# A change to a kernel

A Trainium2 kernel in Tile for eight cores. Each change is traced through the code before it is run; then its result is given, and at the end why.

## The inputs

From the reference program:

~~~python
kernel_name = 'mk_recurrent_d1_jaxref_r4_f56dfe'
_drawn_inputs = setup_float32
def setup_float32(seed: int=0):
    np.random.seed(seed)
    _w = jnp.asarray
    def _L0_attn_setup():
        import jax, jax.numpy as jnp
        import numpy as np
        HEADS = 16
        key = jax.random.key(0)
        ks = jax.random.split(key, 5)
        B, T, D = (2, 512, 512)
        s = 0.02
        return {'x': jax.random.normal(ks[0], (B, T, D), dtype=jnp.float32), 'Wq': jax.random.normal(ks[1], (D, D), dtype=jnp.float32) * s, 'Wk': jax.random.normal(ks[2], (D, D), dtype=jnp.float32) * s, 'Wv': jax.random.normal(ks[3], (D, D), dtype=jnp.float32) * s, 'Wo': jax.random.normal(ks[4], (D, D), dtype=jnp.float32) * s}
    _L0_attn_in = _L0_attn_setup()
    def _L0_ffn_setup():
        import jax, jax.numpy as jnp
        import numpy as np
        LN_EPS = 1e-05
        Q_EPS = 1e-05
        def ternary_quantize(w):
            scale = jnp.mean(jnp.abs(w))
            return jnp.clip(jnp.round(w / (scale + Q_EPS)), -1.0, 1.0)
        def layernorm(x, gamma, beta):
            mu = jnp.mean(x, axis=-1, keepdims=True)
            var = jnp.mean(jnp.square(x - mu), axis=-1, keepdims=True)
            return (x - mu) * jax.lax.rsqrt(var + LN_EPS) * gamma + beta
        key = jax.random.key(0)
        k_x, k_w = jax.random.split(key)
        B, S, D_IN, D_OUT = (4, 512, 512, 512)
        x = jax.random.normal(k_x, (B, S, D_IN), dtype=jnp.float32)
        std = np.sqrt(2.0 / D_OUT).astype(np.float32)
        weight = jax.random.normal(k_w, (D_OUT, D_IN), dtype=jnp.float32) * std
        bias = jnp.zeros((D_OUT,), dtype=jnp.float32)
        ln_gamma = jnp.ones((D_IN,), dtype=jnp.float32)
        ln_beta = jnp.zeros((D_IN,), dtype=jnp.float32)
        return {'x': x, 'weight': weight, 'bias': bias, 'ln_gamma': ln_gamma, 'ln_beta': ln_beta}
    _L0_ffn_in = _L0_ffn_setup()
    _d = {'L0_attn_x': _L0_attn_in['x'], 'L0_attn_Wq': _L0_attn_in['Wq'], 'L0_attn_Wk': _L0_attn_in['Wk'], 'L0_attn_Wv': _L0_attn_in['Wv'], 'L0_attn_Wo': _L0_attn_in['Wo'], 'L0_ffn_weight': _L0_ffn_in['weight'], 'L0_ffn_bias': _L0_ffn_in['bias'], 'L0_ffn_ln_gamma': _L0_ffn_in['ln_gamma'], 'L0_ffn_ln_beta': _L0_ffn_in['ln_beta']}
    _x0 = _d['L0_attn_x']
    _d['L0_attn_x'] = jax.random.normal(jax.random.fold_in(jax.random.key(0), 1), (2, 2048, 512), dtype=_x0.dtype)
    del _x0
    return _d
def setup_float32(seed=0):
    import zlib
    import numpy as np
    out = dict(_drawn_inputs(seed))
    spreads = {'L0_ffn_bias': (0.0, 0.8), 'L0_ffn_ln_gamma': (1.0, 0.6), 'L0_ffn_ln_beta': (0.0, 0.8)}
    factors = {'L0_attn_Wq': 8.0, 'L0_attn_Wk': 8.0}
    for name, (base, spread) in spreads.items():
        noise = np.random.default_rng([zlib.crc32(name.encode()), seed]).standard_normal(out[name].shape)
        drawn = base * np.exp(spread * noise) if base else spread * noise
        out[name] = jnp.asarray(drawn.astype(out[name].dtype))
    for name, factor in factors.items():
        out[name] = (out[name] * factor).astype(out[name].dtype)
    return out
def setup_inputs():
    return {k: jnp.asarray(v).astype(jnp.bfloat16) for k, v in setup_float32(0).items()}
~~~

## The kernel

This version passes the check below.

~~~python
from concourse import bass, mybir
from concourse.replica_groups import get_cc_xor_peer_info
ACT = mybir.ActivationFunctionType
OP = mybir.AluOpType
BF = mybir.dt.bfloat16
F32 = mybir.dt.float32
ENG = mybir.EngineType
N_CORES = 8
GROUPS = [list(range(N_CORES))]
T = 2048
D = 512
P = 128
NT = T // P
DH = 32
CW = 48
VW = 4 * CW
SCALE = 1.0 / (T ** 0.5)
EPS = 1e-5
CHUNKS = [(0, 256), (256, 512), (768, 512), (1280, 512), (1792, 256)]
OWN_TILES = [[0, 4], [1], [2], [3]]
ACT_EVAC = (0, 1)
BG = 0.42
DIRECT = (3, 4)
def input_shard_spec():
    eight = ("core_a", "core_b", "hbm")
    return {
        "L0_attn_x": ("core_a", None, None),
        "L0_attn_Wq": (None, eight),
        "L0_attn_Wk": (None, eight),
        "L0_attn_Wv": (None, eight),
    }
def kernel(tc, ins, outs):
    nc = tc.nc
    x, out = ins["L0_attn_x"], outs[0]
    pid = nc.sync.partition_id()
    grp = nc.sync.snap(pid % 4)
    with (
        tc.sbuf_pool(name="const", bufs=1) as cst,
        tc.sbuf_pool(name="data", bufs=1) as dat,
        tc.sbuf_pool(name="work", bufs=2) as wrk,
        tc.sbuf_pool(name="probs", bufs=12) as prb,
        tc.sbuf_pool(name="hold", bufs=3) as hld,
        tc.psum_pool(name="ps_s", bufs=2) as ps_s,
        tc.psum_pool(name="ps_a", bufs=1) as ps_a,
        tc.psum_pool(name="ps_m", bufs=2) as ps_m,
    ):
        def bank(shape, dt, name):
            return ps_m.tile(shape, dt, name=name, tag="bank")
        def evac(on_act, dst, src):
            if on_act:
                nc.scalar.copy(dst, src)
            else:
                nc.vector.tensor_copy(dst, src)
        def own_of(i):
            k = next(k for k, m in enumerate(OWN_TILES) if i in m)
            r0 = sum(CHUNKS[m][1] // 4 for m in OWN_TILES[k] if m < i)
            return k, r0, CHUNKS[i][1] // 4
        xown = [dat.tile([P, D], BF, name=f"xown{k}") for k in range(4)]
        ends = x[:, :, :].rearrange("o (q r) d -> (o q) r d", r=256)[0:8:7, bass.ds(grp * 64, 64), :]
        nc.sync.dma_start(out=xown[0][:], in_=ends)
        for i in (1, 2, 3):
            t0, w = CHUNKS[i]
            src = x[0:1, t0:t0 + w, :][:, bass.ds(grp * P, P), :].rearrange("o p d -> (o p) d")
            nc.sync.dma_start(out=xown[i][:], in_=src)
        wsb = {}
        for name in ("Wk", "Wq", "Wv"):
            w = cst.tile([P, 4, 64], BF, name=f"w_{name}")
            nc.scalar.dma_start(out=w[:], in_=ins[f"L0_attn_{name}"][:, :].rearrange("(k p) c -> p k c", p=P))
            wsb[name] = w
        fw = cst.tile([P, 4, D], BF, name="fw")
        nc.sync.dma_start(out=fw[:], in_=ins["L0_ffn_weight"][:, :].rearrange("(k p) c -> p k c", p=P))
        wo = cst.tile([P, 4, D], BF, name="wo")
        gb = cst.tile([8, P], BF, name="gb")
        brow = cst.tile([1, D], BF, name="brow")
        def late_loads():
            nc.sync.dma_start(out=gb[0:4, :], in_=ins["L0_ffn_ln_gamma"][:].rearrange("(k p) -> k p", p=P))
            nc.sync.dma_start(out=gb[4:8, :], in_=ins["L0_ffn_ln_beta"][:].rearrange("(k p) -> k p", p=P))
            nc.sync.dma_start(out=brow[:], in_=ins["L0_ffn_bias"][:].rearrange("(o d) -> o d", o=1))
            nc.sync.dma_start(out=wo[:], in_=ins["L0_attn_Wo"][:, :].rearrange("(k p) c -> p k c", p=P))
        half = cst.tile([P, 4], F32, name="half")
        nc.gpsimd.memset(half[:], -0.5)
        idn = cst.tile([P, P], BF, name="idn")
        nc.gpsimd.memset(idn[:], 1.0)
        nc.gpsimd.affine_select(out=idn[:], in_=idn[:], pattern=[[-1, P]], base=0, channel_multiplier=1,
                                compare_op=OP.is_equal, fill=0.0)
        ones = cst.tile([1, P], BF, name="ones")
        nc.vector.memset(ones[:], 1.0)
        warm = cst.tile([1, 1], F32, name="warm")
        nc.scalar.activation(warm[:], half[0:1, 0:1], ACT.Exp)
        V = cst.tile([P, NT, VW], BF, name="V")
        fil = cst.tile([P, D], BF, name="fil")
        nc.vector.memset(fil[:], 0.0)
        hm = cst.tile([P, 2], F32, name="hm")
        nc.gpsimd.memset(hm[:], 0.0)
        for h in range(2):
            for b in range(2):
                nc.gpsimd.memset(hm[64 * b + 32 * h:64 * b + 32 * h + 32, h:h + 1], 1.0)
        ones_f = cst.tile([P, P], F32, name="ones_f")
        hot = cst.tile([P, 80], BF, name="hot")
        ind = cst.tile([64, NT], BF, name="ind")
        def late_constants():
            nc.gpsimd.memset(V[:].rearrange("p j (c e) -> p (j c) e", e=CW)[:, :, DH:CW], 1.0)
            nc.gpsimd.memset(ones_f[:], 1.0)
            nc.gpsimd.memset(hot[:], 0.0)
            nc.gpsimd.memset(hot[:, 15:48:32], 1.0)
            nc.gpsimd.memset(ind[:], 1.0)
            for m in (0, 32):
                d = ind[m:m + 32, :]
                nc.gpsimd.affine_select(out=d, in_=d, pattern=[[-1, NT]], base=-1, channel_multiplier=1,
                                        compare_op=OP.is_ge, fill=0.0)
        def spin(n):
            ps = bank([P, D], F32, "spin")
            for _ in range(n):
                nc.tensor.matmul(ps[:], lhsT=fil[:, 0:P], rhs=fil[:], start=True, stop=True)
        stt = [cst.tile([P, 6], F32, name=f"st{k}") for k in range(4)]
        mv = [cst.tile([P, 2], F32, name=f"mv{k}") for k in range(4)]
        rs = [cst.tile([P, 1], F32, name=f"rs{k}") for k in range(4)]
        xn = [dat.tile([P, D], BF, name=f"xn{k}") for k in range(4)]
        xoT = [dat.tile([P, 4, P], BF, name=f"xoT{k}") for k in range(4)]
        def stats(k):
            nc.vector.bn_stats(stt[k][:], xown[k][:])
            nc.vector.bn_aggr(mv[k][:], stt[k][:])
            nc.vector.tensor_scalar_add(rs[k][:], mv[k][:, 1:2], EPS)
            nc.gpsimd.tensor_tensor(rs[k][:], rs[k][:], half[:, 0:1], op=OP.pow)
        def norm(k):
            nc.vector.tensor_scalar(xn[k][:], xown[k][:], mv[k][:, 0:1], rs[k][:, 0:1], OP.subtract, OP.mult)
        def tr_own(k):
            tp = bank([P, 4, P], BF, "tp")
            for d in range(4):
                nc.tensor.transpose(tp[:, d, :], xn[k][:, d * P:(d + 1) * P], idn[:])
            yield 0.3
            evac(True, xoT[k][:], tp[:])
        def send(dst, src, **pattern):
            cc, sems = link
            sem = sems.pop(0)
            inc = cc.remote_dma_broadcast_einops(dst, src, remote_sem=sem, **pattern)
            cc.wait_inc(sem, inc, acquire=[dst])
        def gather(got, rows):
            cc, sems = link
            sem = sems.pop(0)
            for arm in tc.SwitchCoreId([ENG.Pool], n=128):
                rank = arm.logical % N_CORES
                to = [get_cc_xor_peer_info(arm.logical ^ rank ^ r, r, node_id_4=arm.node_id_4) for r in range(N_CORES)]
                if rank:
                    cc.remote_dma(got[rows, rank, :], got[rows, 0, :], remote_sem=sem, pid=to[rank].peer_pid,
                                  routing_id=to[rank].peer_routing_id, dma_engine_mask=to[rank].peer_dma_mask)
                else:
                    total = sum(bin(to[r].peer_dma_mask).count("1") for r in range(1, N_CORES))
                    cc.wait_inc(sem, total, acquire=[got[rows, :, :]])
        xg = [dat.tile([P, N_CORES, 4, w // 4], BF, name=f"xg{i}") for i, (t0, w) in enumerate(CHUNKS)]
        def share(i):
            k, r0, n = own_of(i)
            send(xg[i][:], xoT[k][:, :, r0:r0 + n], repeat="R p k f -> S p R k f")
        qT, kT = {}, {}
        def proj_kq(i, name):
            t0, w = CHUNKS[i]
            ps = bank([P, 4, w // 4], F32, "proj")
            for k in range(4):
                for b in range(2):
                    nc.tensor.matmul(ps[64 * b:64 * b + 64, :, :], lhsT=wsb[name][:, k, :],
                                     rhs=xg[i][:, 4 * b:4 * b + 4, k, :], start=k == 0, stop=k == 3,
                                     tile_position=(0, 64 * b), skip_group_check=True)
                yield w * 0.00055
            src = ps[:].rearrange("p g f -> p (g f)")
            if name == "Wk":
                kT[i] = dat.tile([P, w], BF, name=f"k{i}")
                evac(i in ACT_EVAC, kT[i][:], src)
            else:
                qT[i] = [dat.tile([P, w], BF, name=f"q{i}{h}") for h in range(2)]
                for h in range(2):
                    if h == 0 and i in ACT_EVAC:
                        nc.scalar.activation(qT[i][h][:], src, ACT.Copy, scale=hm[:, h:h + 1])
                    else:
                        nc.vector.tensor_scalar(qT[i][h][:], src, hm[:, h:h + 1], None, OP.mult)
        def proj_v(i, part=0):
            t0, w = CHUNKS[i]
            n = w // 4
            per = P // n
            ps = bank([P, 2, 2, 64], F32, "vps")
            for a in range(2):
                for b in range(2):
                    for k in range(4):
                        for u in range(per):
                            g = (2 * part + a) * per + u
                            nc.tensor.matmul(ps[u * n:(u + 1) * n, a, b, :], lhsT=xg[i][:, 4 * b + g, k, :],
                                             rhs=wsb["Wv"][:, k, :], start=k == 0, stop=k == 3,
                                             tile_position=(0, u * n), skip_group_check=True)
                    yield 0.16
            j = t0 // P + 2 * part
            dst = V[:, j:j + 2, :].rearrange("p j (c e) -> p (j c) e", e=CW)[:, :, 0:DH]
            nc.vector.tensor_scalar_mul(dst, ps[:].rearrange("p a b (h e) -> p (a b h) e", e=DH), 0.5)
        def key_tile(j):
            for i, (t0, w) in enumerate(CHUNKS):
                if t0 <= j * P < t0 + w:
                    return i, (j * P - t0) // P
        mine = [dat.tile([P, 2, w], BF, name=f"mine{i}") for i, (t0, w) in enumerate(CHUNKS)]
        acc, probs, held, onorm = {}, {}, {}, {}
        def make_bins(i):
            t0, w = CHUNKS[i]
            segs = [(j, max(0, j * P - t0), w - max(0, j * P - t0)) for j in range((t0 + w) // P)]
            first = segs[:1]
            diag = [s for s in segs[1:] if s[0] * P >= t0]
            full = [s for s in segs[1:] if s[0] * P < t0]
            bins = []
            for s in first + diag + full:
                for b in bins:
                    if sum(q[2] for q in b) + s[2] <= 512:
                        b.append(s)
                        break
                else:
                    bins.append([s])
            return bins
        BINS = [make_bins(i) for i in range(len(CHUNKS))]
        def scores(i, q, h):
            t0, w = CHUNKS[i]
            b = BINS[i][q]
            sc = ps_s.tile([P, 2, 512], F32, name="sc")
            at = 0
            for (j, off, n) in b:
                kp, ka = key_tile(j)
                for c in range(2):
                    r = slice(64 * c, 64 * c + 64)
                    nc.tensor.matmul(sc[:, c, at:at + n], lhsT=kT[kp][r, ka * P:(ka + 1) * P],
                                     rhs=qT[i][h][r, off:off + n], start=True, stop=True, tile_position=(64 * c, 0))
                at += n
            pt = prb.tile([P, 2, 512], BF, name="pt")
            nc.scalar.activation(pt[:, :, 0:at], sc[:, :, 0:at], ACT.Exp, scale=SCALE)
            at = 0
            for (j, off, n) in b:
                if j * P >= t0:
                    d = pt[:, :, at:at + P]
                    nc.gpsimd.affine_select(out=d, in_=d, pattern=[[0, 2], [1, P]], base=0,
                                            channel_multiplier=-1, compare_op=OP.is_ge, fill=1.0)
                at += n
            probs[i, q, h] = pt
        def masked(dst, i, a, start):
            j = CHUNKS[i][0] // P + a
            nc.tensor.matmul(dst, lhsT=ind[:, j:j + 1].broadcast_to([64, P]), rhs=vtot[:], start=start, stop=True,
                             skip_group_check=True)
        def values(i, q, h):
            t0, w = CHUNKS[i]
            b = BINS[i][q]
            nb = w // 256
            first = q == 0 and h == 0
            last = q == len(BINS[i]) - 1 and h == 1
            if first:
                acc[i] = ps_a.tile([P, 2, 512], F32, name="acc")
            pt = probs.pop((i, q, h))
            if last and i in DIRECT:
                for a in range(w // P):
                    masked(acc[i][:, a // 2, (a % 2) * VW:(a % 2 + 1) * VW], i, a, False)
            fresh = set(range(nb)) if first else set()
            at = 0
            for z, (j, off, n) in enumerate(b):
                for bt in range(2):
                    c = 2 * bt + h
                    for a in range(off // P, w // P):
                        c0 = (a % 2) * VW + c * CW
                        s0 = at + a * P - off
                        nc.tensor.matmul(acc[i][:, a // 2, c0:c0 + CW], lhsT=pt[:, bt, s0:s0 + P],
                                         rhs=V[:, j, c * CW:(c + 1) * CW], start=a // 2 in fresh,
                                         stop=last and z == len(b) - 1, skip_group_check=True)
                        fresh.discard(a // 2)
                at += n
            if last:
                if i in DIRECT:
                    normalise(i, acc.pop(i)[:, 0:nb, 0:2 * VW])
                else:
                    hd = hld.tile([P, 2, 2 * VW], F32, name="held")
                    nc.vector.tensor_copy(hd[:, 0:nb, :], acc.pop(i)[:, 0:nb, 0:2 * VW])
                    held[i] = hd
        def add_masked(i):
            nb = CHUNKS[i][1] // 256
            h = held.pop(i)
            for z in range(nb):
                ps = bank([P, 2 * VW], F32, "mps")
                for a in range(2):
                    masked(ps[:, a * VW:(a + 1) * VW], i, 2 * z + a, True)
                yield 0.2
                nc.vector.tensor_tensor(h[:, z, :], h[:, z, :], ps[:], OP.add)
            normalise(i, h[:, 0:nb, :])
        def normalise(i, src):
            t0, w = CHUNKS[i]
            nb = w // 256
            s = src.rearrange("p z (c e) -> p z c e", e=CW)
            rec = wrk.tile([P, 2, 8], F32, name="rec")
            nc.vector.reciprocal(rec[:, 0:nb, :].unsqueeze(3), s[:, :, :, DH:DH + 1])
            o = wrk.tile([P, 4, 2, 2, 64], BF, name="o")
            for z in range(nb):
                ot = o[:, 2 * z:2 * z + 2, :, :, :].rearrange("p a b u e -> p (a b) u e")
                nc.vector.tensor_tensor(ot[:, :, 0, :].rearrange("p c (h e) -> p c h e", e=DH),
                                        s[:, z, :, 0:DH].rearrange("p (c h) e -> p c h e", h=2),
                                        rec[:, z, :].rearrange("p (c h) -> p c h", h=2).unsqueeze(3)
                                        .broadcast_to([P, 4, 2, DH]), OP.mult)
            oo = o[:, 0:w // P, :, :, :].rearrange("p a b u e -> p (a b) u e")
            nc.vector.tensor_copy(oo[:, :, 1, :], oo[:, :, 0, :])
            onorm[i] = o
        recvs = [dat.tile([P, N_CORES, w // 4], BF, name=f"recv{i}") for i, (t0, w) in enumerate(CHUNKS)]
        gots = [dat.tile([P, N_CORES, D], BF, name=f"got{k}") for k in range(4)]
        def swap(i):
            t0, w = CHUNKS[i]
            n = w // 4
            o = onorm.pop(i)
            tp = bank([P, 2, w], BF, "tp")
            for a in range(w // P):
                for b in range(2):
                    nc.tensor.transpose(tp[:, b, a * P:(a + 1) * P], o[:, a, b, :, :].rearrange("p u e -> p (u e)"), idn[:])
                yield 0.16
            nc.vector.tensor_copy(mine[i][:], tp[:])
            send(recvs[i][:], mine[i][:].rearrange("p b (g f) -> p (b g) f", f=n), rearrange="R p S f -> S p R f")
        vtot = cst.tile([64, VW], BF, name="vtot")
        def tile_sums():
            ps = bank([64, VW], F32, "vs")
            for j in range(NT):
                nc.tensor.matmul(ps[:], lhsT=hot[:, 15 - j:79 - j], rhs=V[:, j, :], start=j == 0, stop=j == NT - 1)
                if j % 4 == 3:
                    yield 0.4
            nc.vector.tensor_copy(vtot[:], ps[:])
            nc.vector.tensor_tensor(vtot[32:64, :], ps[32:64, :], vtot[32:64, :], OP.subtract)
        wqT = cst.tile([P, 4, D], BF, name="wqT")
        wgT = cst.tile([P, 4, D], BF, name="wgT")
        gbT = cst.tile([P, 8], F32, name="gbT")
        betaB = cst.tile([P, 4, P], BF, name="betaB")
        bias2 = cst.tile([P, D], F32, name="bias2")
        wqn = cst.tile([P, 4, D], BF, name="wqn")
        tot = cst.tile([P, 1], F32, name="tot")
        cc2 = cst.tile([P, 4], F32, name="cc2")
        fwf = fw[:].rearrange("p k c -> p (k c)")
        def weight_sum():
            nc.scalar.activation(wqn[:].rearrange("p k c -> p (k c)"), fwf, ACT.Abs, accum_out=tot[:])
        def quantize():
            ps = bank([P, 1], F32, "totp")
            nc.tensor.matmul(ps[:], lhsT=ones_f[:], rhs=tot[:], start=True, stop=True)
            thr = cst.tile([P, 2], F32, name="thr")
            c = 0.5 / (D * D)
            nc.vector.tensor_scalar(thr[:, 0:1], ps[:], c, 0.5 * EPS, OP.mult, OP.add)
            nc.vector.tensor_scalar(thr[:, 1:2], ps[:], -c, -0.5 * EPS, OP.mult, OP.add)
            lo = cst.tile([P, 4 * D], BF, name="lo")
            nc.vector.tensor_scalar(lo[:], fwf, thr[:, 1:2], None, OP.is_lt)
            wqf = wqn[:].rearrange("p k c -> p (k c)")
            nc.vector.tensor_scalar(wqf, fwf, thr[:, 0:1], None, OP.is_gt)
            nc.vector.tensor_tensor(wqf, wqf, lo[:], OP.subtract)
        def gate_terms():
            tg = bank([P, 8], BF, "tg")
            nc.tensor.transpose(tg[:], gb[:], idn[0:8, 0:8])
            yield 0.1
            nc.vector.tensor_copy(gbT[:], tg[:])
            nc.vector.tensor_copy(betaB[:], gbT[:, 4:8].unsqueeze(2).broadcast_to([P, 4, P]))
            den = cst.tile([P, 4], F32, name="den2")
            for k in range(4):
                nc.vector.tensor_scalar(den[:, k:k + 1], mv[k][:, 1:2], 1.0 + EPS, EPS * EPS, OP.mult, OP.add)
            nc.vector.reciprocal(den[:], den[:])
            for k in range(4):
                nc.vector.scalar_tensor_tensor(cc2[:, k:k + 1], mv[k][:, 1:2], EPS, den[:, k:k + 1],
                                               op0=OP.add, op1=OP.mult)
            root = cst.tile([P, 4], F32, name="root")
            nc.gpsimd.memset(root[:], 0.5)
            nc.gpsimd.tensor_tensor(cc2[:], cc2[:], root[:], op=OP.pow)
        def quant_tr(k0):
            tp = bank([P, 2, D], BF, "tp")
            for k in range(2):
                for a in range(4):
                    nc.tensor.transpose(tp[:, k, a * P:(a + 1) * P], wqn[:, a, (k0 + k) * P:(k0 + k + 1) * P], idn[:])
                yield 0.3
            nc.vector.tensor_copy(wqT[:, k0:k0 + 2, :], tp[:])
        def gate_bias():
            ps = bank([P, D], F32, "bps")
            nc.tensor.matmul(ps[:], lhsT=ones[:], rhs=brow[:], start=True, stop=False)
            for k in range(4):
                nc.tensor.matmul(ps[:], lhsT=betaB[:, k, :], rhs=wqT[:, k, :], start=False, stop=k == 3)
                yield 0.27
            nc.vector.tensor_copy(bias2[:], ps[:])
            for k in range(4):
                nc.vector.tensor_scalar(wgT[:, k, :], wqT[:, k, :], gbT[:, k:k + 1], None, OP.mult)
        gate = [cst.tile([P, D], F32, name=f"gate{k}") for k in range(4)]
        def make_gate(a):
            ps = bank([P, D], F32, "hps")
            for k in range(4):
                nc.tensor.matmul(ps[:], lhsT=xoT[a][:, k, :], rhs=wgT[:, k, :], start=k == 0, stop=k == 3)
                yield 0.27
            h = wrk.tile([P, D], F32, name="h")
            nc.vector.scalar_tensor_tensor(h[:], ps[:], cc2[:, a:a + 1], bias2[:], op0=OP.mult, op1=OP.add)
            th = wrk.tile([P, D], F32, name="th")
            nc.scalar.activation(th[:], h[:], ACT.Tanh, scale=0.5)
            nc.vector.scalar_tensor_tensor(gate[a][:], th[:], 1.0, h[:], op0=OP.add, op1=OP.mult)
        def deliver(i):
            t0, w = CHUNKS[i]
            own, r0, n = own_of(i)
            rows = slice(r0, r0 + n)
            recv, got = recvs[i], gots[own]
            ps = [bank([P, D], F32, "ops") for u in range(2)]
            for k in range(4):
                for u in range(2):
                    r = slice(64 * u, 64 * u + 64)
                    nc.tensor.matmul(ps[u][rows, :], lhsT=recv[r, 2 * k + u, :], rhs=wo[r, k, :], start=k == 0,
                                     stop=k == 3, tile_position=(64 * u, r0), skip_group_check=True)
                yield 0.27
            sg = wrk.tile([P, D], F32, name="sg")
            nc.vector.tensor_copy(sg[rows, :], ps[0][rows, :])
            nc.vector.tensor_tensor(sg[rows, :], ps[1][rows, :], sg[rows, :], OP.add)
            nc.vector.tensor_tensor(sg[rows, :], sg[rows, :], gate[own][rows, :], OP.mult)
            nc.vector.tensor_tensor(got[rows, 0, :], sg[rows, :], xown[own][rows, :], OP.add)
            gather(got, rows)
            for b in range(2):
                dst = out[b, t0:t0 + w, :].rearrange("(g i) d -> i g d", g=4)
                nc.sync.dma_start(out=dst, in_=got[rows, 4 * b:4 * b + 4, :])
        order = [(i, q) for i in range(len(CHUNKS)) for q in range(len(BINS[i]))]
        u0 = [2 * order.index((i, 0)) for i in range(len(CHUNKS))]
        tasks, done, state = [], set(), {"now": 0, "budget": 0.0, "cur": None}
        def task(name, at, f, *a):
            tasks.append((name, at, f, a))
        def call(f):
            f()
            return iter(())
        def step():
            if state["cur"] is None:
                for t in tasks:
                    if t[1] <= state["now"]:
                        tasks.remove(t)
                        state["cur"] = (t[0], t[2](*t[3]))
                        break
                else:
                    return False
            name, gen = state["cur"]
            try:
                state["budget"] -= next(gen)
            except StopIteration:
                done.add(name)
                state["cur"] = None
                return False
            return True
        def background():
            state["budget"] = min(state["budget"] + BG, BG)
            while state["budget"] > 0 and step():
                pass
        def finished(*names):
            for n in names:
                while n not in done:
                    if state["cur"] is None:
                        t = next(t for t in tasks if t[0] == n)
                        tasks.remove(t)
                        state["cur"] = (t[0], t[2](*t[3]))
                    step()
                if state["cur"] and state["cur"][0] == n:
                    state["cur"] = None
        def run(*gens):
            for g in gens:
                for _ in g:
                    pass
        task("v1", 2, proj_v, 1, 0)
        task("v1b", 2, proj_v, 1, 1)
        task("k2", 3, proj_kq, 2, "Wk")
        task("q2", 3, proj_kq, 2, "Wq")
        task("v2", 3, proj_v, 2, 0)
        task("v2b", 3, proj_v, 2, 1)
        task("qa", 3, quant_tr, 0)
        task("qb", 3, quant_tr, 2)
        task("k3", u0[2] + 2, proj_kq, 3, "Wk")
        task("q3", u0[2] + 2, proj_kq, 3, "Wq")
        task("v3", u0[2] + 2, proj_v, 3, 0)
        task("v3b", u0[2] + 2, proj_v, 3, 1)
        task("gt", u0[2] + 2, gate_terms)
        task("gb", u0[2] + 4, gate_bias)
        task("g0", u0[2] + 2, make_gate, 0)
        task("v4", u0[2] + 9, proj_v, 4)
        task("sums", u0[3], tile_sums)
        task("m0", u0[3] + 2, add_masked, 0)
        task("m1", u0[3] + 3, add_masked, 1)
        task("k4", u0[3] + 4, proj_kq, 4, "Wk")
        task("s0", u0[3] + 6, swap, 0)
        task("m2", u0[3] + 7, add_masked, 2)
        task("s1", u0[3] + 7, swap, 1)
        task("g1", u0[3] + 8, make_gate, 1)
        task("s2", u0[3] + 9, swap, 2)
        task("q4", u0[3] + 9, proj_kq, 4, "Wq")
        task("d0", u0[3] + 12, deliver, 0)
        task("g2", u0[3] + 12, make_gate, 2)
        task("d1", u0[3] + 14, deliver, 1)
        task("g3", u0[3] + 14, make_gate, 3)
        task("d2", u0[3] + 18, deliver, 2)
        task("s3", u0[4] + 6, swap, 3)
        task("d3", u0[4] + 11, deliver, 3)
        blank = [gots[k][:, r, :] for k in range(4) for r in range(1, N_CORES)]
        queue = []
        def drain(keep):
            for _ in range(2):
                if len(queue) <= keep:
                    return
                i, q, h = queue[0]
                if (q, h) == (0, 0):
                    if i and len(queue) < keep + 3 and state["now"] < 2 * len(order):
                        return
                if i and q == 0 and h == 0:
                    finished(*(n for n in (f"v{i}", f"v{i}b") if any(t[0] == n for t in tasks) or
                               state["cur"] and state["cur"][0] == n))
                if i in DIRECT and q == len(BINS[i]) - 1:
                    finished("sums")
                values(*queue.pop(0))
        link = [None, None]
        shared = [t[:] for t in (*xg, *recvs, *gots)]
        with (
            tc.manual_schedule(engines={ENG.PE, ENG.DVE, ENG.Activation, ENG.Pool}),
            tc.collective(replica_groups=GROUPS, shared_outs=shared, sems=15) as cc,
        ):
            link[:] = cc, list(cc.sems)
            late_constants()
            spin(14)
            stats(0)
            stats(1)
            norm(0)
            run(tr_own(0))
            share(0)
            norm(1)
            run(tr_own(1))
            share(1)
            spin(7)
            weight_sum()
            stats(2)
            stats(3)
            norm(2)
            norm(3)
            run(proj_kq(0, "Wk"), proj_kq(0, "Wq"))
            run(tr_own(2))
            share(2)
            late_loads()
            for z, (i, q) in enumerate(order):
                for h in range(2):
                    state["now"] = 2 * z + h
                    if q == 0 and h == 0 and i > 1:
                        finished(f"k{i}", f"q{i}")
                    scores(i, q, h)
                    queue.append((i, q, h))
                    background()
                    if blank and i == 2 and q > 3:
                        for _ in range(3):
                            if blank:
                                nc.gpsimd.memset(blank.pop(), 0.0)
                    if z == 0 and h == 1:
                        run(tr_own(3))
                        share(3)
                        share(4)
                        run(proj_v(0), proj_kq(1, "Wk"), proj_kq(1, "Wq"))
                        quantize()
                    drain(4)
            state["now"] += 1
            finished(*(t[0] for t in list(tasks)))
            while queue:
                drain(0)
            run(swap(4), deliver(4))
~~~

## The check

Each version is built for the chip and then run in the instruction-level simulator with its race detector on. The run must end, and the outputs must be finite and agree with the reference within bounds. A version can fail by a data race, a semaphore race, a deadlock, NaN or inf, wrong values, a read of memory that it has not written, or a refusal by the build. The simulator fills memory that was never written with NaN and refuses most reads of bytes that still belong to an earlier tile. Tile gives a tile its slot at its first write; tiles of one tag take their slots in the order in which the code first writes them, while other ready work may be reordered; a deadlock over slots is found when the kernel is built.

## Change 1, to the kernel above

~~~diff
--- before.py
+++ after.py
@@ -62,13 +62,13 @@
             t0, w = CHUNKS[i]
             src = x[0:1, t0:t0 + w, :][:, bass.ds(grp * P, P), :].rearrange("o p d -> (o p) d")
             nc.sync.dma_start(out=xown[i][:], in_=src)
+        fw = cst.tile([P, 4, D], BF, name="fw")
+        nc.scalar.dma_start(out=fw[:], in_=ins["L0_ffn_weight"][:, :].rearrange("(k p) c -> p k c", p=P))
         wsb = {}
         for name in ("Wk", "Wq", "Wv"):
             w = cst.tile([P, 4, 64], BF, name=f"w_{name}")
             nc.scalar.dma_start(out=w[:], in_=ins[f"L0_attn_{name}"][:, :].rearrange("(k p) c -> p k c", p=P))
             wsb[name] = w
-        fw = cst.tile([P, 4, D], BF, name="fw")
-        nc.sync.dma_start(out=fw[:], in_=ins["L0_ffn_weight"][:, :].rearrange("(k p) c -> p k c", p=P))
         wo = cst.tile([P, 4, D], BF, name="wo")
         gb = cst.tile([8, P], BF, name="gb")
         brow = cst.tile([1, D], BF, name="brow")
@@ -235,6 +235,7 @@
             probs[i, q, h] = pt
         def masked(dst, i, a, start):
             j = CHUNKS[i][0] // P + a
+            dst = dst.rearrange("p (c e) -> p c e", e=CW)[:, :, 0:DH + 1]
             nc.tensor.matmul(dst, lhsT=ind[:, j:j + 1].broadcast_to([64, P]), rhs=vtot[:], start=start, stop=True,
                              skip_group_check=True)
         def values(i, q, h):
@@ -277,7 +278,9 @@
                 for a in range(2):
                     masked(ps[:, a * VW:(a + 1) * VW], i, 2 * z + a, True)
                 yield 0.2
-                nc.vector.tensor_tensor(h[:, z, :], h[:, z, :], ps[:], OP.add)
+                hz = h[:, z, :].rearrange("p (c e) -> p c e", e=CW)[:, :, 0:DH + 1]
+                mz = ps[:].rearrange("p (c e) -> p c e", e=CW)[:, :, 0:DH + 1]
+                nc.vector.tensor_tensor(hz, hz, mz, OP.add)
             normalise(i, h[:, 0:nb, :])
         def normalise(i, src):
             t0, w = CHUNKS[i]
@@ -308,15 +311,16 @@
                 yield 0.16
             nc.vector.tensor_copy(mine[i][:], tp[:])
             send(recvs[i][:], mine[i][:].rearrange("p b (g f) -> p (b g) f", f=n), rearrange="R p S f -> S p R f")
-        vtot = cst.tile([64, VW], BF, name="vtot")
+        vtot = cst.tile([64, 4, DH + 1], BF, name="vtot")
         def tile_sums():
-            ps = bank([64, VW], F32, "vs")
+            ps = bank([64, 4, DH + 1], F32, "vs")
             for j in range(NT):
-                nc.tensor.matmul(ps[:], lhsT=hot[:, 15 - j:79 - j], rhs=V[:, j, :], start=j == 0, stop=j == NT - 1)
+                nc.tensor.matmul(ps[:], lhsT=hot[:, 15 - j:79 - j], rhs=V[:, j, :].rearrange("p (c e) -> p c e", e=CW)[:, :, 0:DH + 1],
+                                 start=j == 0, stop=j == NT - 1)
                 if j % 4 == 3:
                     yield 0.4
             nc.vector.tensor_copy(vtot[:], ps[:])
-            nc.vector.tensor_tensor(vtot[32:64, :], ps[32:64, :], vtot[32:64, :], OP.subtract)
+            nc.vector.tensor_tensor(vtot[32:64, :, :], ps[32:64, :, :], vtot[32:64, :, :], OP.subtract)
         wqT = cst.tile([P, 4, D], BF, name="wqT")
         wgT = cst.tile([P, 4, D], BF, name="wgT")
         gbT = cst.tile([P, 8], F32, name="gbT")
@@ -453,31 +457,26 @@
         task("q2", 3, proj_kq, 2, "Wq")
         task("v2", 3, proj_v, 2, 0)
         task("v2b", 3, proj_v, 2, 1)
-        task("qa", 3, quant_tr, 0)
-        task("qb", 3, quant_tr, 2)
+        task("g1", 8, make_gate, 1)
         task("k3", u0[2] + 2, proj_kq, 3, "Wk")
         task("q3", u0[2] + 2, proj_kq, 3, "Wq")
         task("v3", u0[2] + 2, proj_v, 3, 0)
         task("v3b", u0[2] + 2, proj_v, 3, 1)
-        task("gt", u0[2] + 2, gate_terms)
-        task("gb", u0[2] + 4, gate_bias)
-        task("g0", u0[2] + 2, make_gate, 0)
         task("v4", u0[2] + 9, proj_v, 4)
-        task("sums", u0[3], tile_sums)
-        task("m0", u0[3] + 2, add_masked, 0)
-        task("m1", u0[3] + 3, add_masked, 1)
-        task("k4", u0[3] + 4, proj_kq, 4, "Wk")
-        task("s0", u0[3] + 6, swap, 0)
-        task("m2", u0[3] + 7, add_masked, 2)
-        task("s1", u0[3] + 7, swap, 1)
-        task("g1", u0[3] + 8, make_gate, 1)
-        task("s2", u0[3] + 9, swap, 2)
-        task("q4", u0[3] + 9, proj_kq, 4, "Wq")
-        task("d0", u0[3] + 12, deliver, 0)
-        task("g2", u0[3] + 12, make_gate, 2)
-        task("d1", u0[3] + 14, deliver, 1)
+        task("sums", u0[2] + 12, tile_sums)
+        task("m0", u0[3] - 1, add_masked, 0)
+        task("m1", u0[3], add_masked, 1)
+        task("s0", u0[3] + 2, swap, 0)
+        task("s1", u0[3] + 3, swap, 1)
+        task("m2", u0[3] + 6, add_masked, 2)
+        task("g2", u0[3] + 6, make_gate, 2)
+        task("d0", u0[3] + 7, deliver, 0)
+        task("s2", u0[3] + 8, swap, 2)
+        task("d1", u0[3] + 10, deliver, 1)
+        task("k4", u0[3] + 10, proj_kq, 4, "Wk")
+        task("q4", u0[3] + 10, proj_kq, 4, "Wq")
         task("g3", u0[3] + 14, make_gate, 3)
-        task("d2", u0[3] + 18, deliver, 2)
+        task("d2", u0[3] + 15, deliver, 2)
         task("s3", u0[4] + 6, swap, 3)
         task("d3", u0[4] + 11, deliver, 3)
         blank = [gots[k][:, r, :] for k in range(4) for r in range(1, N_CORES)]
@@ -504,7 +503,9 @@
         ):
             link[:] = cc, list(cc.sems)
             late_constants()
-            spin(14)
+            late_loads()
+            weight_sum()
+            spin(11)
             stats(0)
             stats(1)
             norm(0)
@@ -513,16 +514,15 @@
             norm(1)
             run(tr_own(1))
             share(1)
+            quantize()
             spin(7)
-            weight_sum()
             stats(2)
             stats(3)
+            run(proj_kq(0, "Wk"), proj_kq(0, "Wq"))
             norm(2)
             norm(3)
-            run(proj_kq(0, "Wk"), proj_kq(0, "Wq"))
-            run(tr_own(2))
+            run(quant_tr(0), tr_own(2))
             share(2)
-            late_loads()
             for z, (i, q) in enumerate(order):
                 for h in range(2):
                     state["now"] = 2 * z + h
@@ -536,11 +536,10 @@
                             if blank:
                                 nc.gpsimd.memset(blank.pop(), 0.0)
                     if z == 0 and h == 1:
-                        run(tr_own(3))
+                        run(proj_v(0), quant_tr(2), tr_own(3))
                         share(3)
                         share(4)
-                        run(proj_v(0), proj_kq(1, "Wk"), proj_kq(1, "Wq"))
-                        quantize()
+                        run(proj_kq(1, "Wk"), proj_kq(1, "Wq"), gate_terms(), gate_bias(), make_gate(0))
                     drain(4)
             state["now"] += 1
             finished(*(t[0] for t in list(tasks)))
~~~

### Trace

1. The hunks, in order.
   - The `fw` load moves from `nc.sync` to `nc.scalar`, ahead of the three weight loads.
   - `masked` narrows `dst` to `[P,4,33]`, step 48. `add_masked` adds only `0:DH+1` of each 48.
   - `vtot` and the `vs` bank become `[64,4,33]`, and the V operand is sliced alike.
   - Tasks: `qa`, `qb`, `gt`, `gb`, `g0` go. `g1` is at 8, `sums` at `u0[2]+12`, and the masked adds, swaps, delivers, `k4`, `q4` are moved.
   - Prologue: `late_loads`, `weight_sum`, `quantize` come earlier, spin falls 14 to 11, and `proj_kq(0)` runs before `norm(2)`.
   - `quant_tr`, `gate_terms`, `gate_bias`, `make_gate(0)` are run directly.

2. Loads. `fw[:]` is written by one DMA under that name and read by `weight_sum` and `quantize`. `gb`, `brow`, `wo` are written by `late_loads`, now before every reader. Two queues feeding distinct tiles need no mutual order, and Tile tracks the read-after-write. This closes.

3. Operand shapes. `masked` receives `acc[i][:, a // 2, ...]` of 192 columns, which splits as 4 x 48 and slices to 4 x 33 = 132 columns. `rhs=vtot[:]` has 64 partitions and 4 x 33. `lhsT` is `ind` broadcast to `[64,128]`. The output spans at most 768 bytes inside one 2 KiB bank. In `tile_sums`, `hot[:, 15-j:79-j]` is 64 wide: j=0 gives 15:79, j=15 gives 0:64, both inside 80. The output is 132 fp32, 528 bytes.

4. Are unwritten PSUM columns read? The `mps` bank has 8 groups, each with 0:33 written and 33:48 not. `mz` slices exactly 0:33, and `hz` matches at `[P,8,33]`. The held copy reads all 384 columns of `acc`, but `values` still writes 48 columns of V per head, for both h. `normalise` reads only 0:DH and DH. `vtot` is copied whole from a fully written `ps`. No unwritten word reaches an operand.

5. Accumulation bits. In `add_masked` both a=0 and a=1 use start=True in one bank. The Trainium skill's PSUM page says the second clears bits but not data; neither result is accumulated on afterwards, so the data stays. In the DIRECT chunks `masked` has start False and arrives when `last`. Chunk 3 has 13 bins and chunk 4 has 8, so heads of h=0 and h=1 both have bits set on those columns since bin 0. The sums add as intended on 33 columns, and the untouched 15 are never used.

6. Unit numbers. Bins per chunk: chunk 0 has 1, chunk 1 has 5 ([0],[2],[3,5],[4],[1]), chunk 2 has 9, chunk 3 has 13, chunk 4 has 8 ([0,14],[15,1], then six pairs). So `u0` = 0, 2, 12, 30, 56 with 72 units in total.

7. Does `sums`, at 24, read V before tiles 12..15 exist? `step` takes the first eligible entry in list order. `v1`, `v2`, `v3`, `v3b` (14) and `v4` (21) all stand before `sums` and are all eligible by 24. `finished("sums")` is called first at chunk 3's last bin, drained at unit 58 or later. `proj_v(0)` runs at z=0. The ones columns come from `late_constants`. All 16 tiles are written first.

8. Does any masked add pop a missing `held`? Chunk 1's last unit is 11, drained at 15. For chunk 2's head (unit 12) the queue waits until 7 entries, at unit 18, pops two, and at unit 19 pops two more to reach 4. The last item of chunk 2, unit 29, leaves at 33. `m0` is at 29, `m1` at 30, `m2` at 36, so all are present. `held` has three slots and three users.

9. Slots of `o`, two. List order is m0, m1, s0, s1, m2, s2. o0 and o1 are taken, s0 and s1 read them, and only then m2 takes slot 0. Chunk 3's `normalise` comes at unit 59 and uses the slot that s1 left. `s3` at 62 follows. Chunk 4's `normalise` follows s2. No writer waits on a reader issued behind it.

10. Gates. `g1` at 8 reads `cc2`, `wgT`, `bias2`, all made at unit 1 by the run of `gate_terms()`, `gate_bias()`. Those read `mv[0..3]` (stats 2 and 3 precede) and `wqT` halves 0:2 and 2:4 from `quant_tr(0)` and `quant_tr(2)`, both after `quantize`, which is after `weight_sum`. `gate[0]` is ready before d0 (37), g1 before d1 (40), g2 (36) before d2 (45), g3 (44) before d3 (67).

11. Tag `bank`, two slots. At unit 1 no background generator is open, since the earliest task is at 2. Hence the direct runs start with no held bank. Later only `state["cur"]` is open, and `finished` completes it before starting another. `deliver` takes two banks with none else open. `quantize` releases its one before `spin(7)` rotates on.

12. Could the reordered DVE stream deadlock across cores? `norm(2)` now sits behind the chunk 0 projection evacuations, which wait for every core's `share(0)`. That share depends on stats, `norm(0)` and `tr_own(0)`, all ahead of it. No core needs `share(2)` for it.

13. Remote writes against the blanking. Memsets of `gots` slots 1..7 run at units 20 to 29: ten units of three cover 28. The last, `gots[0]` slot 1, is at unit 29. Peers write core 0's `got` only in `deliver(0)`, which consumes core 0's swap of chunk 0. s0 now starts at 32 or later, still after the last memset in Pool's fixed order. The printed lines do not show which engine issues the send; `gather` uses a Pool switch. Even moved four units earlier, the program order memset then send is kept.

14. Semaphores: 5 shares, 5 swaps, 5 gathers pop 15, one each. d0 now precedes s2, identically on all cores. Core 0's `gather` wait needs only peers' deliver of chunk 0, which needs core 0's s0, already sent. No cycle forms.

15. Weighing: the riskiest access is the remote write into `got` with deliveries moved earlier, closed by s0 at 32 against the last memset at 29. The narrowed columns are matched at every reader. The forecast is a pass.

Verdict before the run: it passes the check (chance of passing: 88 in 100).

### Result

The version failed with a data race.

~~~text
concourse.bass_interp.WorkerRaceCondition: Worker process crashed during simulation: 1 (exit code 1)
Worker 1 raised bass_rust.RaceCondition: Multi-core race on got0_195: prior op issued by core 0, current op issued by core 3 (detected on core 0)
WRITE(got0_195) without proper synchronization with prior op WRITE(got0_195) which is core 0 Pool instruction #72, but this WRITE is only synchronized with core 0 Pool instructions through #46.
Prior Instruction I-1039 :  PL Memset out=[dt.bfloat16@got0_195_set+1536:[[4096, 128], [1, 512]]] mode=Const constant=0  layer=timed_kernel
Current Instruction I-1442 :  PL RemoteDMAHostgenTriggerAnt wait:S[monotonic_255]>=R[Pool_monotonic_255_cnt] out=[dt.bfloat16@got0_195_set+1536:[[4096, 64], [1, 512]]] in=[dt.bfloat16@got0_195_set:[[4096, 64], [1, 512]]] local_sem_update=SyncUpdate(sync_type='semaphore', id=116, ant_name='DMAHOSTGEN0_88', update_mode='sem-add-imm', update_value=16, update_reg=None) dma_engine_masks=[65535] alu_ops=[0] n_srcs=[1] n_dsts=[1] dst_core_ids=[4] dst_routing_ids=[0] dst_write_sems=[108] dst_write_sem_names=['collective_7_88'] src_core_ids=[256] src_read_sems=[256] src_read_sem_names=['']  layer=timed [cut]
Prior Instruction Traceback:
File "kernel.py", line 537, in kernel
nc.gpsimd.memset(blank.pop(), 0.0)
Current Instruction Traceback:
File "kernel.py", line 533, in kernel
background()
File "kernel.py", line 438, in background
while state["budget"] > 0 and step():
File "kernel.py", line 430, in step
state["budget"] -= next(gen)
File "kernel.py", line 407, in deliver
gather(got, rows)
~~~

## Trying a fix

The current write is core 3's `gather` into slot 3 of core 0's `got0`; the prior write is core 0's memset, Pool #72. It is ordered only through #46. Recounted: 15 constant operations, 4 `stats` pows, 2 in `gate_terms`, 5 shares and 20 affine_selects make 46; 28 memsets are #47 to #74, slot 3 the 26th, so #72. The send of `swap(0)` after them in Pool's queue does not order their completion; of Pool's work it carries here only what its data waited for, the chunk 2 masks. Chunk 3's first mask is at unit 32, used by `values` at 37. The change moved `s0` from 36 to 32. Step 13 wrongly trusted issue order. One cure is a waited-for Pool operation behind all blanking: blanking in chunk 1 puts chunk 2's masks behind it, for all four `gots`, without delaying the deliveries.

~~~diff
--- before.py
+++ after.py
@@ -532,5 +532,5 @@
                     queue.append((i, q, h))
                     background()
-                    if blank and i == 2 and q > 3:
+                    if blank and i == 1:
                         for _ in range(3):
                             if blank:
~~~

Chunk 1 has ten units of three memsets, enough for 28. Chunk 2's affine_selects at units 14 to 19 then follow every memset, and PE waits for them in `values` before the transposes of `swap(0)`, so each delivery is ordered behind the blanking. No allocation, slot or semaphore changes. The remaining risk is a later fault that the race hid, in the moved tasks or narrowed sums; the trace's shape and slot counts make it small. Chance of passing: 89 in 100.

The patched version passed the check.

The run confirms that the patched version passes the check; it was not run on a chip. The patch cures the fault: all 28 memsets now stand before chunk 2's masks, which the send's data waits for. It keeps every task number, but gives up the blanking's place in chunk 2 and puts it among chunk 1's masks on Pool. Chunk 2's units 12 to 18, four memsets each, would also hold 28 before unit 19's mask.

## Why change 1 failed

A write made ready by a send is not ordered behind local work merely issued before the send, only behind work whose completion had been waited for (or drained) ahead of it, here `mine[0]` and the PE work behind it. In the kernel before the change, `s0` could not start before 36 and stood behind `sums` and `k4`, so the swap likely came after `values(3,1,0)` at 37. That is inferred.

On a chip only the checker objects, as far as the evidence shows: the memsets precede the send on Pool, and a send, receive and projection follow before the write.

The trace in hindsight. Step 13 reached the right pair, then closed on "the program order memset then send is kept", although it admitted that the issuing engine is not printed. The Trainium skill's GPSIMD page says that completion gates only what waits on the instruction's semaphore. Step 13 is also loose in saying that peers write core 0's `got` only in `deliver(0)`: `deliver(4)` writes `gots[0]` too, in rows 64 to 127, but later. Step 15 repeats the false closing.

The printed code had the answer. `send` depends on `mine[i]`, a DVE copy of PE transposes, and PE learns of Pool through the `affine_select` on `pt`. With `q > 3` every mask of chunk 2 precedes the memsets; the patched version, with `i == 1`, puts them all after.

The trace's counts (`u0` = 0, 2, 12, 30, 56, memsets at units 20 to 29) hold on recount. Step 14 followed semaphore counts and cycles only, and did not ask what the moved `s0` had made known about Pool.

To carry over. When a send that licenses peers' remote writes is moved earlier, list the semaphore waits behind its data and check that they cover the last local access to the remote target, since Pool issue order is not counted as that access's completion.
